# A change to a kernel

A Trainium2 kernel in raw Bass. Each change is traced through the code before it is run; then its result is given, and at the end why.

## The inputs

From the reference program:

~~~python
kernel_name = 'mk_adaln_ffn_d2_seqx_r4_22ac69'
~~~

The reference program's inputs, by name, type and shape:

~~~text
x: float32 [8, 256, 512]
cond_2048: float32 [8, 512]
L0_cond_W_emb: float32 [512, 1024]
L0_cond_b_emb: float32 [1024]
L0_cond_g_norm: float32 [512]
L0_cond_W_qkv: float32 [512, 1536]
L0_cond_g_q: float32 [32]
L0_cond_g_k: float32 [32]
L0_cond_W_out: float32 [512, 512]
L0_ffn_w_up_q: int32 [2048, 512]
L0_ffn_w_up_scale: float32 [2048, 8]
L0_ffn_b_up: float32 [2048]
L0_ffn_w_up_lora_a: float32 [512, 16]
L0_ffn_w_up_lora_b: float32 [16, 2048]
L0_ffn_w_down_q: int32 [512, 2048]
L0_ffn_w_down_scale: float32 [512, 32]
L0_ffn_b_down: float32 [512]
L0_ffn_w_down_lora_a: float32 [2048, 16]
L0_ffn_w_down_lora_b: float32 [16, 512]
L1_cond_coupling: float32 [512, 512]
L1_cond_bias: float32 [512]
L1_ffn_Wr: float32 [512, 8]
L1_ffn_Wg: float32 [8, 512, 352]
L1_ffn_Wu: float32 [8, 512, 352]
L1_ffn_Wd: float32 [8, 352, 512]
L1_ffn_Sg: float32 [512, 1408]
L1_ffn_Su: float32 [512, 1408]
L1_ffn_Sd: float32 [1408, 512]
L1_ffn_Wsg: float32 [512, 1]
~~~

## The kernel

This version passes the check below. Parts that the changes do not touch are left out, as marked.

~~~python
import concourse.bass as bass
from concourse import mybir
from contextlib import ExitStack
F32, F16, BF16, I32 = mybir.dt.float32, mybir.dt.float16, mybir.dt.bfloat16, mybir.dt.int32
ALU = mybir.AluOpType
ACT = mybir.ActivationFunctionType
AX = mybir.AxisListType
P = 128
E1, F1, FS = 8, 352, 1408
LANES = P // E1
TE = F1 // LANES
TS = FS // P
TILES = TE + TS
Q_BITS = 8
B, T, N = 8, 256, 512
NC = N // P
HEADS, DH = 16, 32
HPC = P // DH
H0 = 2048
HC = H0 // P
QBLOCK = 64
R = 16
PIECE = 1024
PIECES = 2 * NC * H0 // PIECE
DT, EPSILON, ALPHA, BETA, CLAMP = 0.01, 0.08, 0.7, 0.8, 20.0
def layer0(nc, dram, xs, wk, w_split):
    ctx = ExitStack()
    with ctx:
        sb = lambda n, s, d=F32: ctx.enter_context(nc.sbuf_tensor(n, s, d))
        sem = lambda n: ctx.enter_context(nc.semaphore(n))
# ... lines 31 to 44 left out
        sq = work[:, 0:1024].rearrange("p (c t) -> p c t", c=NC)
# ... lines 46 to 71 left out
        bank = [ctx.enter_context(nc.psum_tensor(f"l0bank{i}", [P, 512], F32)) for i in range(8)]
# ... lines 73 to 75 left out
        S = {n: sem("l0_" + n) for n in names}
# ... lines 77 to 80 left out
        RELUS = HC // 2
        def ffn_schedule():
            heads, n = [], 4
            for h in range(HEADS):
                k = 2 if h < 12 else 1
                heads.append(list(range(n, n + k)))
                n += k
            assert n == 2 * HC
            return [0, 1], [2, 3], heads
# ... lines 90 to 117 left out
            def load_half(tile, a, reads):
                sp.wait_ge(S["half_read"], reads)
                sp.sem_inc(S["seq"], 1)
                sp.dma_start(half_in[a][:], dram["w_tiles"][bass.ds(tile, 1), :, a * N:(a + 1) * N].rearrange("o p n -> (o p) n")).then_inc(half_loaded[a], 16)
# ... lines 122 to 167 left out
            def link(ins):
                steps[0] += 1
                ins.then_inc(S["gmax"], 1)
                pl.wait_ge(S["gmax"], steps[0])
# ... lines 172 to 205 left out
            def relu(n, j):
                act.wait_ge(S["p_up"], n * RELUS + j + 1)
                for i in range(2):
                    ins = act.activation(hid[:, 2 * j + i, :], D[j % 2][:, i * T:(i + 1) * T], ACT.Relu, bias=b_up[:, 2 * j + i:2 * j + i + 1])
                ins.then_inc(S["a_up"], 1)
# ... lines 211 to 216 left out
                def square(c):
                    act.wait_ge(S["p_qk"], b * NC + c + 1)
                    act.activation(sqh[:, c % 2], G[c % 2][:].rearrange("p (a t) -> p a t", a=2), ACT.Square).then_inc(S["a_sq"], 1)
# ... lines 220 to 304 left out
                def head_norm(c):
                    pe.wait_ge(S["a_sq"], b * NC + c + 1)
                    if c >= 2:
                        pe.wait_ge(S["a_hr"], b * NC + c - 1)
                    mm(Rb[c % 2][:], headones[:], sqh[:, c % 2].rearrange("p a t -> p (a t)"), start=True, stop=True).then_inc(S["p_hr"], 1)
# ... lines 310 to 325 left out
                def scores(h):
                    c, r = h // HPC, DH * (h % HPC)
                    if h == 0:
                        pe.wait_ge(S["d_qk"], b * NC + NC)
                    if h >= 2:
                        pe.wait_ge(S["a_exp"], b * HEADS + h - 1)
                    for qc in range(2):
                        ins = mm(G[h % 2][:, qc * T:(qc + 1) * T], qk[r:r + DH, c, 0, qc * P:(qc + 1) * P], qk[r:r + DH, c, 1, :], start=True, stop=True)
                    ins.then_inc(S["p_s"], 1)
                def transposed(h):
                    pe.wait_ge(S["a_exp"], b * HEADS + h + 1)
                    if h >= 2:
                        pe.wait_ge(S["d_pt"], b * HEADS + h - 1)
                    for kc in range(2):
                        for qc in range(2):
                            ins = nc.tensor.transpose(Rb[h % 2][:, kc * T + qc * P:kc * T + (qc + 1) * P], pr[:, h % 2, qc, kc * P:(kc + 1) * P], ident[:])
                    ins.then_inc(S["p_t"], 1)
                def weighted(h):
                    pe.wait_ge(S["d_pt"], b * HEADS + h + 1)
                    if h == 0:
                        pe.wait_ge(S["a_v"], b * 2 + 2)
                    for qc in range(2):
                        for kc in range(2):
                            ins = mm(Ob[qc][:, h * DH:(h + 1) * DH], prT[:, h % 2, kc, qc * P:(qc + 1) * P], v[:, kc, h * DH:(h + 1) * DH],
                                     start=(kc == 0), stop=(kc == 1))
                    if h == HEADS - 1:
                        ins.then_inc(S["p_pv"], 1)
# ... lines 353 to 390 left out
        def _(dve):
            count = [0]
            def link(ins, at=None):
                count[0] += 1
                ins.then_inc(S["chain"], 1)
                dve.wait_ge(S["chain"], count[0] if at is None else at + count[0])
            dve.wait_ge(S["vec_in"], 48)
            dve.wait_ge(S["mm_ss"], 1)
# ... lines 399 to 404 left out
            KD = 2
            def restore(h):
                u = h % 2
                dmas = [3 if n < PIECES // 2 else 5 for n in range(PIECES)]
                dve.wait_ge(codes_in[u], 16 * sum(dmas[u:h + 1:2]))
                dve.scalar_tensor_tensor(scales[u], codes[u], 7.5, scales[u], ALU.subtract, ALU.mult).then_inc(S["scaled"], 1)
                dve.wait_ge(S["mm_lora"], h + 1)
                dve.wait_ge(S["scaled"], h + 1)
# ... lines 413 to 419 left out
            def second(n, i):
                dve.wait_ge(S["p_dn"], n * 2 + i + 1)
                for c in (2 * i, 2 * i + 1):
                    slot = xv[:, c, bass.ds(n, 1), :].rearrange("p o t -> p (o t)")
                    ins = dve.scalar_tensor_tensor(slot, D[i][:, (c % 2) * T:(c % 2 + 1) * T], bias2[:, c:c + 1], slot, ALU.add, ALU.add)
                ins.then_inc(S["d_x2"], 1)
            def batch(b, ffn):
# ... lines 427 to 438 left out
                def row_max(h):
                    dve.wait_ge(S["p_s"], b * HEADS + h + 1)
                    dve.tensor_reduce(nmax[:, h % 2, :], G[h % 2][:].rearrange("p (a t) -> p a t", a=2), AX.X, ALU.max, negate=True).then_inc(S["d_max"], 1)
                row_max(0)
                for h in range(HEADS):
# ... lines 444 to 465 left out
                for i in range(2):
                    dve.wait_ge(S["p_wo"], b * 2 + i + 1)
                    if i == 0:
                        dve.wait_ge(S["d_ot"], b * 2 + 2)
                    dve.tensor_tensor(x1[:, 2 * i:2 * i + 2, :].rearrange("p a t -> p (a t)"), G[i][:], oT[:, 2 * i:2 * i + 2, :].rearrange("p a t -> p (a t)"), ALU.add).then_inc(S["d_x1"], 1)
                assert count[0] == KD
            batch(0, False)
# ... lines 473 to 476 left out
G = 32
NG = T // G
GT = G * B
W = NC * B
RK = [DT / 2, DT / 2, DT, DT / 6]
SHIFT = 2.0 ** 13
def linear_terms():
    import numpy as np
    q, p, d, q2, q3, q4 = np.eye(6)
    e = EPSILON * BETA
    p2 = p + DT / 2 * e * (q - p)
    p3 = p + DT / 2 * e * (q2 - p2)
    p4 = p + DT * e * (q3 - p3)
    rows = [q + RK[0] * (d - p / BETA), q + RK[1] * (d - p2 / BETA), q + RK[2] * (d - p3 / BETA),
            (-q + q2 + 2 * q3 + q4) / 3 + RK[3] * (d - p4 / BETA),
            (-p + p2 + 2 * p3 + p4) / 3 + RK[3] * e * (q4 - p4)]
    return np.array(rows)
def layer1(nc, dram, xs, wk, w_split, out):
    ctx = ExitStack()
    with ctx:
        sb = lambda n, s, d=F32: ctx.enter_context(nc.sbuf_tensor(n, s, d))
        sem = lambda n: ctx.enter_context(nc.semaphore(n))
        cT = sb("cT", [P, NC, N])
        chi = sb("chi", [P, NC, N], F16)
        clo = sb("clo", [P, NC, N], F16)
        kp = sb("kp", [P, 8])
        b_scan = sb("b_scan1", [P, NC])
        unshift = sb("unshift", [P, NC])
        state = [sb(f"state{s}", [P, W]) for s in range(4)]
        qraw = sb("qraw", [P, W])
        pst = sb("pst", [P, W])
        th = sb("th", [P, NC, 2, B], F16)
        t32 = sb("t32", [P, W])
        sq = sb("sq1", [P, W]); cub = sb("cub", [P, W]); base = sb("base", [P, W]); part = sb("part", [P, W])
        cq, cp, cd = (sb(n, [P, 5, W]) for n in ("coef_q", "coef_p", "coef_d"))
        c2 = sb("coef2", [P, 3, W]); c3 = sb("coef3", [P, 2, W]); c4 = sb("coef4", [P, 2, W])
        A = [sb(f"lin{u}", [P, 5, W]) for u in range(2)]
        md, mp_ = (sb(n, [P, 5, W]) for n in ("from_drive", "from_p"))
        mq = sb("from_q", [P, 4, W])
        ms, ms3, ms4 = (sb(n, [P, r, W]) for n, r in (("from_q2", 3), ("from_q3", 2), ("from_q4", 2)))
        zeros = sb("zeros", [P, 512], BF16)
        trace = sb("trace", [P, NC, G, B])
        qg = sb("qg", [P, NC, GT])
        qh = sb("qh", [P, 2, NC, GT], F16)
# ... lines 521 to 525 left out
        rt = sb("rt", [P, 2, E1 + 1]); top = sb("top", [P, 2, 8]); topi = sb("topi", [P, 2, 8], mybir.dt.uint32); topf = sb("topf", [P, 2, 8])
        ex = sb("ex", [P, 2, E1 + 1]); es = sb("es", [P, 2, 4]); msk = sb("msk", [P, 2, 2, E1]); wide = sb("wide", [P, 2, 2, P])
        neg = sb("neg", [P, 2])
        gates = sb("gates", [P, 2, GT])
        sg = sb("sg", [P, GT]); ha = sb("ha", [P, GT]); hb = sb("hb", [P, GT]); hg = sb("hg", [P, 2, GT])
        oo = sb("oo", [P, NC, G, B])
        pscan = ctx.enter_context(nc.psum_tensor("pscan", [P, NC, 2, B], F32))
        pg = ctx.enter_context(nc.psum_tensor("pg", [P, 512], F32))
        pu = ctx.enter_context(nc.psum_tensor("pu", [P, 512], F32))
        pd = [ctx.enter_context(nc.psum_tensor(f"pd{i}", [P, 512], F32)) for i in range(2)]
        pr_ = ctx.enter_context(nc.psum_tensor("prouter", [P, 512], F32))
        names = ("cin vin eye par mx kps scale_rdy linit coef th_ready t32_ready sq_ready tl_ready ic_ready q_ready clip_ready pclip_ready e_ready "
                 "traced lin_ready copied q_high q_low dchain pchain wg0 wg1 wd0 wd1 up_done dn_done gate_done sg_ready ha_ready hb_ready hid_ready fin out_ready stored "
                 "spseq plseq dveseq rt_mm rt_max rt_exp rt_wide rt_tr gates_ready rchain rachain").split()
        S = {n: sem("l1_" + n) for n in names}
        wsem = [S["wg0"], S["wg1"]]; dsem = [S["wd0"], S["wd1"]]
        block = ctx.enter_context(nc.Block())
        v3 = lambda ap: ap.rearrange("p (c b) -> p c b", b=B)
        xv = xs[:, 0:NC * B * T].rearrange("p (c b t) -> p c b t", c=NC, b=B)
        def drive(t):
            return xs[:, bass.ds(t, NC * B * T)].rearrange("p (c b t) -> p c b t", c=NC, b=B)[:, :, :, 0]
        coefs = linear_terms()
# ... lines 548 to 551 left out
            def group(seg, scan, old):
                if old:
                    last_tile(seg - 1)
                for i in range(2):
                    for u in range(2):
                        step(seg, i, u, G + seg * G + 2 * i + u, scan, True, old)
                with eng.Fori(2, G // 2) as i:
                    for u in range(2):
                        step(seg, i, u, G + seg * G + 2 * i + u, scan, True, old)
# ... lines 561 to 565 left out
        def gate_row(i, u):
            return (i * 3) // 32 if u else (i * 3 - 3) // 32
        @block.sync
        def _(sp):
            sp.dma_start(cT[:], dram["coupling"]).then_inc(S["cin"], 16)
            sp.dma_start(b_scan[:], dram["b_scan"]).then_inc(S["vin"], 16)
            sp.dma_start(wr[:], dram["w_router"]).then_inc(S["vin"], 16)
            sp.dma_start(state[0][:], dram["cond"]).then_inc(S["vin"], 16)
            sp.dma_start(qraw[:], dram["cond"]).then_inc(S["vin"], 16)
            def load_up(tile, slot, done):
                sp.wait_ge(S["up_done"], done)
                sp.sem_inc(S["spseq"], 1)
                sp.dma_start(wgu[:, slot].rearrange("p a h c f -> p (a h c f)"),
                             w_split[bass.ds(tile, 1), :, :].rearrange("o p n -> (o p) n")).then_inc(wsem[slot], 16)
            def load_down(tile, slot, done):
                sp.wait_ge(S["dn_done"], done)
                sp.sem_inc(S["spseq"], 1)
                sp.dma_start(wd[:, slot, :],
                             dram["w_tiles"][bass.ds(tile, 1), :, 2 * N:3 * N].rearrange("o p n -> (o p) n")).then_inc(dsem[slot], 16)
            def store(seg):
                sp.wait_ge(S["out_ready"], seg * NC + NC)
                sp.sem_inc(S["spseq"], 1)
                sp.dma_start(out[:, :, bass.ds(seg * G, G), :], oo[:]).then_inc(S["stored"], 16)
            def group(seg, old):
                done = seg * TILES + 2
# ... lines 591 to 608 left out
        def _(pl):
            pl.memset(ident[:], 0.0).then_inc(S["eye"], 1)
            pl.wait_ge(S["eye"], 1)
            pl.affine_select(out=ident[:], in_=ident[:], compare_op=ALU.not_equal, fill=1.0, base=0,
                             pattern=[[-1, P]], channel_multiplier=1).then_inc(S["eye"], 1)
            for e in range(E1):
                pl.memset(lanes[:, e:e + 1], float(e))
            for r in range(5):
                for tile, col in ((cq, 0), (cp, 1), (cd, 2)):
                    pl.memset(tile[:, r, :], float(coefs[r, col]))
                if r >= 2:
                    pl.memset(c2[:, r - 2, :], float(coefs[r, 3]))
                if r >= 3:
                    pl.memset(c3[:, r - 3, :], float(coefs[r, 4]))
                    pl.memset(c4[:, r - 3, :], float(coefs[r, 5]))
            pl.memset(xs[:, NC * B * T:], 0.0)
            pl.memset(zeros[:], 0.0).then_inc(S["coef"], 1)
            pl.wait_ge(S["mx"], 1)
            pl.partition_all_reduce(kp[:, 1:2], kp[:, 0:1], P, bass.bass_isa.ReduceOp.max).then_inc(S["par"], 1)
            pl.wait_ge(S["coef"], 1)
            rows = lambda ap, n: ap.unsqueeze(1).to_broadcast([P, n, W])
            K = 7
            def next_linear(t, u, k, at, pclips):
                dv = drive(t).unsqueeze(1).to_broadcast([P, 5, NC, B])
                pl.tensor_tensor(md[:].rearrange("p r (c b) -> p r c b", b=B), dv, cd[:].rearrange("p r (c b) -> p r c b", b=B), ALU.mult).then_inc(S["pchain"], 1)
                pl.wait_ge(S["pclip_ready"], pclips)
                pl.tensor_tensor(mp_[:], rows(pst[:], 5), cp[:], ALU.mult).then_inc(S["pchain"], 1)
                pl.wait_ge(S["pchain"], at + k + 2)
                pl.tensor_tensor(A[u][:], md[:], mp_[:], ALU.add).then_inc(S["lin_ready"], 1)
                pl.wait_ge(S["lin_ready"], t + 1)
                pl.sem_inc(S["plseq"], 1)
            next_linear(0, 0, 0, 0, 1)
            def step(seg, i, u, t, scan, tile, old):
                if not scan:
                    return
                at = 2 + t * K
                pl.wait_ge(S["clip_ready"], t + 1)
                pl.tensor_tensor(mq[:], rows(state[0][:], 4), cq[:, 1:5, :], ALU.mult).then_inc(S["pchain"], 1)
                pl.wait_ge(S["pchain"], at + 1)
                pl.tensor_tensor(A[u][:, 1:5, :], A[u][:, 1:5, :], mq[:], ALU.add).then_inc(S["e_ready"], 1)
                pl.wait_ge(S["q_ready"], t * 4 + 2)
                pl.tensor_tensor(ms[:], rows(state[1][:], 3), c2[:], ALU.mult).then_inc(S["pchain"], 1)
                pl.wait_ge(S["e_ready"], t * 3 + 1)
                pl.sem_inc(S["plseq"], 1)
                pl.wait_ge(S["pchain"], at + 2)
                pl.tensor_tensor(A[u][:, 2:5, :], A[u][:, 2:5, :], ms[:], ALU.add).then_inc(S["e_ready"], 1)
                pl.wait_ge(S["q_ready"], t * 4 + 3)
                pl.tensor_tensor(ms3[:], rows(state[2][:], 2), c3[:], ALU.mult).then_inc(S["pchain"], 1)
                pl.wait_ge(S["e_ready"], t * 3 + 2)
                pl.sem_inc(S["plseq"], 1)
                pl.wait_ge(S["pchain"], at + 3)
                pl.tensor_tensor(A[u][:, 3:5, :], A[u][:, 3:5, :], ms3[:], ALU.add).then_inc(S["pchain"], 1)
                pl.wait_ge(S["q_ready"], t * 4 + 4)
                pl.sem_inc(S["plseq"], 1)
                pl.wait_ge(S["pchain"], at + 4)
                pl.tensor_tensor(ms4[:], rows(state[3][:], 2), c4[:], ALU.mult).then_inc(S["pchain"], 1)
                pl.wait_ge(S["pchain"], at + 5)
                pl.tensor_tensor(A[u][:, 3:5, :], A[u][:, 3:5, :], ms4[:], ALU.add).then_inc(S["e_ready"], 1)
                pl.wait_ge(S["e_ready"], t * 3 + 3)
                pl.sem_inc(S["plseq"], 1)
                next_linear(t + 1, 1 - u, 5, at, t + 2)
            walk(pl, step, lambda seg: None)
        @block.scalar
        def _(act):
            act.wait_ge(S["scale_rdy"], 1)
            nc.scalar.preload_act_table_set("exp_and_others")
            def step(seg, i, u, t, scan, tile, old):
                for s in range(4):
                    if scan:
                        src = qraw if s == 0 else state[s]
                        act.wait_ge(S["q_ready"], t * 4 + s + 1)
                        act.activation(th[:, :, 0, :], v3(src[:]), ACT.Tanh).then_inc(S["th_ready"], 1)
                        act.activation(t32[:], src[:], ACT.Tanh).then_inc(S["t32_ready"], 1)
                        if s == 0:
                            act.wait_ge(S["clip_ready"], t + 1)
                        act.activation(sq[:], state[s][:], ACT.Square).then_inc(S["sq_ready"], 1)
                    if tile:
                        at = (i, u, s) if isinstance(i, int) else None
                        if at == (0, 0, 0):
                            act.wait_ge(S["traced"], seg * G + G)
                            act.activation(qg[:], trace[:].rearrange("p c t b -> p c (t b)"), ACT.Copy).then_inc(S["copied"], 1)
                        elif at == (0, 0, 1):
                            act.wait_ge(S["up_done"], seg * TILES + 2)
                            act.activation(qh[:, 0], trace[:].rearrange("p c t b -> p c (t b)"), ACT.Copy, scale=2.0 ** Q_BITS).then_inc(S["q_high"], 1)
                        elif at == (0, 0, 3):
                            act.wait_ge(S["rt_max"], seg + 1)
                            for c in range(2):
                                act.activation(ex[:, c, 0:E1], rt[:, c, 0:E1], ACT.Exp, bias=neg[:, c:c + 1], accum_out=es[:, c, 0:1])
                                ins = act.activation(ex[:, c, E1:E1 + 1], rt[:, c, E1:E1 + 1], ACT.Exp, scale=-1.0)
                            ins.then_inc(S["rt_exp"], 1)
                        if at == (0, 1, 0):
                            silu(seg * TILES)
                        elif s == 2 and (at is None or at[:2] != (0, 0)):
                            silu(seg * TILES + 2 * i + u)
            def silu(n):
                act.wait_ge(S["gate_done"], n + 1)
                act.activation(sg[:], pg[:, 0:GT], ACT.Tanh, scale=wk[:, 3:4]).then_inc(S["sg_ready"], 1)
            walk(act, step, lambda seg: silu(seg * TILES + TILES - 1))
        @block.tensor
        def _(pe):
            mm = nc.tensor.matmul
            pe.wait_ge(S["eye"], 2)
            pe.wait_ge(S["vin"], 64)
            pe.wait_ge(S["scale_rdy"], 1)
            pe.wait_ge(S["coef"], 1)
            pe.sem_inc(S["up_done"], 2)
            pe.sem_inc(S["dn_done"], 2)
            def split_product(dst, slot, a, ks):
                for k in ks:
                    for w, q in ((0, 0), (0, 1), (1, 0)):
                        ins = mm(dst[:, 0:GT], wgu[:, slot, a, w, k, :], qh[:, q, k, :],
                                 start=(k == 0 and w == q), stop=(k == NC - 1 and w == 1))
                return ins
            def gate(slot, n, ks):
                if 0 in ks:
                    pe.wait_ge(wsem[slot], 16 * loads(slot, n))
                    pe.wait_ge(S["ha_ready"], n[0] * TILES + n[1] + 1)
                    pe.wait_ge(S["q_low"], n[0] + 1)
                ins = split_product(pg, slot, 0, ks)
                if NC - 1 in ks:
                    ins.then_inc(S["gate_done"], 1)
            def up(slot, n, ks):
                if 0 in ks:
                    pe.wait_ge(S["hb_ready"], n[0] * TILES + n[1] + 1)
                ins = split_product(pu, slot, 1, ks)
                if NC - 1 in ks:
                    ins.then_inc(S["up_done"], 1)
            def down(slot, seg, j, dloads, ms_):
                if 0 in ms_:
                    pe.wait_ge(S["hid_ready"], seg * TILES + j + 1)
                    pe.wait_ge(dsem[slot], dloads)
                for m in ms_:
                    ins = mm(pd[m // 2][:, (m % 2) * GT:(m % 2 + 1) * GT], wd[:, slot, m * P:(m + 1) * P], hg[:, slot, :],
                             start=False, stop=False, skip_group_check=True)
                if NC - 1 in ms_:
                    ins.then_inc(S["dn_done"], 1)
            def loads(slot, n):
                seg, i = n[0], n[2]
                return seg * (17 if slot == 0 else 16) + i + 1
            def down_loads(u, seg, i):
                return 16 * (seg * 17 + i + 1) if u else 16 * (seg * 16 + i)
            def step(seg, i, u, t, scan, tile, old):
                if tile:
                    n = (seg, 2 * i + u, i)
                    def part(j, ms_):
                        g = seg if j < G // 2 else seg - 1
                        down(j % 2, g, j, down_loads((j + 1) % 2, g, (j + 1) // 2), ms_)
                    slots = [lambda: (down(u, seg, 2 * i + u - 2, None, [3]), gate(u, n, [0, 1])),
                             lambda: (gate(u, n, [2, 3]), up(u, n, [0])),
                             lambda: up(u, n, [1, 2, 3]),
                             lambda: down(1 - u, seg, 2 * i + u - 1, down_loads(u, seg, i), [0, 1, 2])]
                    if isinstance(i, int) and (i, u) == (0, 0):
                        slots = [lambda: (part(TILES - 3, [3]), part(TILES - 2, [0, 1])) if old else None,
                                 lambda: (part(TILES - 2, [2, 3]) if old else None, route(seg)),
                                 lambda: part(TILES - 1, [0, 1, 2]) if old else None,
                                 lambda: (part(TILES - 1, [3]) if old else None, gate(0, n, [0, 1, 2, 3]))]
                    elif isinstance(i, int) and (i, u) == (0, 1):
                        slots = [lambda: up(0, (seg, 0, 0), [0, 1, 2, 3]),
                                 lambda: gate(1, n, [0, 1, 2, 3]),
                                 lambda: (up(1, n, [0, 1, 2, 3]), spread_gates(seg)),
                                 lambda: clear(seg, old)]
                    elif isinstance(i, int) and (i, u) == (1, 0):
                        slots[0] = lambda: (part(0, [0, 1, 2, 3]), gate(0, n, [0, 1]))
                for s in range(4):
                    if scan:
                        pe.wait_ge(S["th_ready"], t * 4 + s + 1)
                        for m in range(NC):
                            for k in range(NC):
                                mm(pscan[:, m, 0, :], clo[:, k, m * P:(m + 1) * P], th[:, k, 0, :], start=(m == 0 and k == 0), stop=False, skip_group_check=True)
                        pe.wait_ge(S["tl_ready"], t * 4 + s + 1)
                        for m in range(NC):
                            for k in range(NC):
                                ins = mm(pscan[:, m].rearrange("p a b -> p (a b)"), chi[:, k, m * P:(m + 1) * P], th[:, k].rearrange("p a b -> p (a b)"),
                                         start=False, stop=(k == NC - 1), skip_group_check=True)
                        ins.then_inc(S["ic_ready"], 1)
                    if tile:
                        slots[s]()
            def route(seg):
                pe.wait_ge(S["copied"], seg + 1)
                for c in range(2):
                    for k in range(NC):
                        ins = mm(pr_[:, 16 * c:16 * c + E1 + 1], qg[:, k, c * P:(c + 1) * P], wr[:, k, :], start=(k == 0), stop=(k == NC - 1))
                ins.then_inc(S["rt_mm"], 1)
            def spread_gates(seg):
                pe.wait_ge(S["rt_wide"], seg + 1)
                for r in range(2):
                    for c in range(2):
                        ins = nc.tensor.transpose(pr_[:, r * GT + c * P:r * GT + (c + 1) * P], wide[:, c, r, :], ident[:])
                ins.then_inc(S["rt_tr"], 1)
            def clear(seg, old):
                if old:
                    pe.wait_ge(S["out_ready"], seg * NC)
                for i in range(2):
                    mm(pd[i][:], zeros[:, 0:P], zeros[:], start=True, stop=False, skip_group_check=True)
            def last_tile(seg):
                n = (seg, TILES - 1, 16)
                gate(0, n, [0, 1, 2, 3])
                up(0, n, [0, 1, 2, 3])
# ... lines 807 to 811 left out
        def _(dve):
            setup = [0]
            def link(ins):
                setup[0] += 1
                ins.then_inc(S["rchain"], 1)
                dve.wait_ge(S["rchain"], setup[0])
            dve.wait_ge(S["cin"], 16)
            dve.tensor_reduce(kp[:, 0:1], cT[:].rearrange("p c n -> p (c n)"), AX.X, ALU.max, apply_absolute_value=True).then_inc(S["mx"], 1)
            dve.wait_ge(S["par"], 1)
            link(dve.tensor_scalar(kp[:, 1:2], kp[:, 1:2], 2.0 ** -100, None, ALU.max))
            ki = kp[:].bitcast(I32)
            link(dve.tensor_scalar(ki[:, 2:3], ki[:, 1:2], 0x7F800000, None, ALU.bitwise_and))
            link(dve.reciprocal(kp[:, 3:4], kp[:, 2:3]))
            link(dve.tensor_scalar(kp[:, 3:4], kp[:, 3:4], SHIFT, None, ALU.mult))
            for s in range(4):
                link(dve.tensor_scalar(kp[:, 4 + s:5 + s], kp[:, 2:3], RK[s] / SHIFT, None, ALU.mult))
            link(dve.tensor_scalar(chi[:], cT[:], kp[:, 3:4], None, ALU.mult))
            link(dve.scalar_tensor_tensor(clo[:], cT[:], kp[:, 3:4], chi[:], ALU.mult, ALU.subtract))
            dve.wait_ge(S["vin"], 64)
            link(dve.tensor_scalar(unshift[:], b_scan[:], -1.0, ALPHA / BETA, ALU.mult, ALU.add))
            dve.tensor_scalar(pst[:], state[0][:], BETA, ALPHA, ALU.mult, ALU.subtract).then_inc(S["pclip_ready"], 1)
            link(dve.tensor_scalar(wk[:, 3:4], wk[:, 1:2], 0.5, None, ALU.mult))
            dve.sem_inc(S["scale_rdy"], 1)
            dve.sem_inc(S["q_ready"], 1)
            dve.sem_inc(S["clip_ready"], 1)
            dve.sem_inc(S["ha_ready"], 1)
            dve.sem_inc(S["hb_ready"], 1)
            dve.sem_inc(S["stored"], 16)
            K = 13
            router = []
            def step(seg, i, u, t, scan, tile, old):
                k = [0]
                def chain(ins, wait=True):
                    k[0] += 1
                    ins.then_inc(S["dchain"], 1)
                    if wait:
                        dve.wait_ge(S["dchain"], t * K + k[0])
# ... lines 849 to 852 left out
                for s in range(4):
# ... lines 854 to 881 left out
                            late.append(lambda: act_gate(seg * TILES + n))
                    if scan:
                        nxt = state[s + 1] if s < 3 else qraw
                        dve.wait_ge(S["t32_ready"], t * 4 + s + 1)
                        dve.tensor_tensor(th[:, :, 1, :], v3(t32[:]), th[:, :, 0, :], ALU.subtract).then_inc(S["tl_ready"], 1)
                        dve.wait_ge(S["sq_ready"], t * 4 + s + 1)
                        chain(dve.scalar_tensor_tensor(cub[:], sq[:], -3.0, state[s][:], ALU.add, ALU.mult), False)
                        for work in gap:
                            work()
                        dve.wait_ge(S["dchain"], t * K + k[0])
                        if s == 0:
                            chain(dve.scalar_tensor_tensor(base[:], cub[:], -RK[s] / 3, state[0][:], ALU.mult, ALU.add))
                            dve.wait_ge(S["lin_ready"], t + 1)
                            chain(dve.tensor_tensor(base[:], base[:], A[u][:, 0, :], ALU.add), False)
                        else:
                            dve.wait_ge(S["e_ready"], t * 3 + s)
                            chain(dve.scalar_tensor_tensor(base[:], cub[:], -RK[s] / 3, A[u][:, s, :], ALU.mult, ALU.add), False)
                        if s == 3:
                            dve.tensor_scalar(pst[:], A[u][:, 4, :], BETA * CLAMP - ALPHA, -BETA * CLAMP - ALPHA, ALU.min, ALU.max).then_inc(S["pclip_ready"], 1)
                        for work in idle:
                            work()
                        dve.wait_ge(S["dchain"], t * K + k[0])
                        dve.wait_ge(S["ic_ready"], t * 4 + s + 1)
                        chain(dve.scalar_tensor_tensor(v3(part[:]), pscan[:, :, 1, :], kp[:, 4 + s:5 + s], v3(base[:]), ALU.mult, ALU.add))
                        dve.scalar_tensor_tensor(v3(nxt[:]), pscan[:, :, 0, :], kp[:, 4 + s:5 + s], v3(part[:]), ALU.mult, ALU.add).then_inc(S["q_ready"], 1)
                        if s == 3:
                            dve.wait_ge(S["q_ready"], t * 4 + 5)
                            dve.tensor_scalar(state[0][:], qraw[:], CLAMP, -CLAMP, ALU.min, ALU.max).then_inc(S["clip_ready"], 1)
                            if at == (0, 0):
                                dve.wait_ge(S["copied"], seg + 1)
                                dve.wait_ge(S["q_high"], seg + 1)
                            dve.tensor_scalar(trace[:, :, bass.ds(2 * i + u, 1), :].rearrange("p c o b -> p c (o b)"), v3(qraw[:]), CLAMP, -CLAMP, ALU.min, ALU.max).then_inc(S["traced"], 1)
                    else:
                        for work in gap + idle:
                            work()
                    for work in late:
                        work()
            def act_gate(n, at_once=False):
                if at_once:
                    dve.wait_ge(S["hb_ready"], n + 1)
                dve.wait_ge(S["sg_ready"], n + 1)
                dve.scalar_tensor_tensor(ha[:], sg[:], 1.0, pg[:, 0:GT], ALU.add, ALU.mult).then_inc(S["ha_ready"], 1)
            def hidden_up(seg, j, at_once=False):
                n = seg * TILES + j
                if at_once and not (isinstance(n, int) and n == 0):
                    dve.wait_ge(S["hid_ready"], n)
                dve.wait_ge(S["up_done"], n + 3)
                dve.wait_ge(S["ha_ready"], n + 2)
                dve.scalar_tensor_tensor(hb[:], pu[:, 0:GT], wk[:, 1:2], ha[:], ALU.mult, ALU.mult).then_inc(S["hb_ready"], 1)
            def hidden_gate(seg, j, slot, row):
                n = seg * TILES + j
                dve.wait_ge(S["hb_ready"], n + 2)
                dve.wait_ge(S["dn_done"], n + 2 if isinstance(j, int) and j == 0 else n + 1)
                g = gates[:, bass.ds(row, 1), :].rearrange("p o t -> p (o t)") if not isinstance(row, int) else gates[:, row, :]
                dve.scalar_tensor_tensor(hg[:, slot, :], hb[:], wk[:, 1:2], g, ALU.mult, ALU.mult).then_inc(S["hid_ready"], 1)
            def low_parts(seg):
                dve.wait_ge(S["q_high"], seg + 1)
                dve.scalar_tensor_tensor(qh[:, 1], trace[:].rearrange("p c t b -> p c (t b)"), 2.0 ** Q_BITS, qh[:, 0], ALU.mult, ALU.subtract).then_inc(S["q_low"], 1)
            def sums(seg, c):
                dve.wait_ge(S["dn_done"], seg * TILES + TILES + 2)
                dve.wait_ge(S["stored"], 16 * seg + 16)
                dve.scalar_tensor_tensor(oo[:, c], pd[c // 2][:, (c % 2) * GT:(c % 2 + 1) * GT].rearrange("p (t b) -> p t b", b=B), unshift[:, c:c + 1],
                                         xv[:, c, :, bass.ds(seg * G, G)].rearrange("p b t -> p t b"), ALU.add, ALU.add).then_inc(S["out_ready"], 1)
            RL = 10
            def route(seg):
                k = [0]
                base_ = setup[0]
                def chain(ins, wait=True):
                    k[0] += 1
                    ins.then_inc(S["rchain"], 1)
                    if wait:
                        dve.wait_ge(S["rchain"], base_ + seg * RL + k[0])
                def largest():
                    dve.wait_ge(S["rt_mm"], seg + 1)
                    chain(dve.tensor_copy(rt[:], pr_[:, 0:32].rearrange("p (c e) -> p c e", c=2)[:, :, 0:E1 + 1]))
                    dve.sem_inc(S["dveseq"], 1)
                    for c in range(2):
                        ins = dve.max(top[:, c, :], rt[:, c, 0:E1])
                    chain(ins)
                    dve.sem_inc(S["dveseq"], 1)
                    for c in range(2):
                        dve.max_index(topi[:, c, :], top[:, c, :], rt[:, c, 0:E1])
                    dve.tensor_scalar(neg[:], top[:, :, 0:1].rearrange("p c o -> p (c o)"), -1.0, None, ALU.mult).then_inc(S["rt_max"], 1)
                def chosen():
                    dve.wait_ge(S["rt_max"], seg + 1)
                    chain(dve.tensor_copy(topf[:], topi[:]))
                    for c in range(2):
                        ins = dve.tensor_scalar(msk[:, c, 0, :], lanes[:], topf[:, c, 0:1], None, ALU.is_equal)
                    chain(ins)
                    for c in range(2):
                        ins = dve.scalar_tensor_tensor(msk[:, c, 1, :], lanes[:], topf[:, c, 1:2], msk[:, c, 0, :], ALU.is_equal, ALU.add)
                    chain(ins)
                def weights():
                    dve.wait_ge(S["rt_exp"], seg + 1)
                    chain(dve.tensor_scalar(es[:, :, 1:2], es[:, :, 0:1], 2.0, None, ALU.mult), False)
                    chain(dve.tensor_scalar(es[:, :, 2:3], ex[:, :, E1:E1 + 1], 1.0, 2.0, ALU.add, ALU.mult))
                    chain(dve.reciprocal(es[:, :, 1:3], es[:, :, 1:3]))
                    for c in range(2):
                        ins = dve.scalar_tensor_tensor(msk[:, c, 0, :], msk[:, c, 1, :], es[:, c, 1:2], ex[:, c, 0:E1], ALU.mult, ALU.mult)
                    chain(ins)
                def widened():
                    for c in range(2):
                        dve.tensor_copy(wide[:, c, 0, :].rearrange("p (e r) -> p e r", r=LANES), msk[:, c, 0, :].unsqueeze(2).to_broadcast([P, E1, LANES]))
                        ins = dve.tensor_copy(wide[:, c, 1, :], es[:, c, 2:3].to_broadcast([P, P]))
                    ins.then_inc(S["rt_wide"], 1)
                def spread():
                    dve.wait_ge(S["rt_tr"], seg + 1)
                    chain(dve.tensor_copy(gates[:].rearrange("p a t -> p (a t)"), pr_[:]))
                    dve.sem_inc(S["dveseq"], 1)
                    assert k[0] == RL, k
                return [largest, chosen, weights, widened, spread]
            def last_tile(seg):
                hidden_up(seg, TILES - 2)
                hidden_gate(seg, TILES - 2, 1, 1)
                act_gate(seg * TILES + TILES - 1)
# ... lines 997 to 1001 left out
def build(nc, dram, out):
    w_split = nc.dram_tensor("w_split", (TILES, P, 4 * N), F16, kind="Internal").ap()
    with nc.sbuf_tensor("xs", [P, NC * B * T + T], F32) as xs, nc.sbuf_tensor("wk", [P, 4], F32) as wk:
        layer0(nc, dram, xs, wk, w_split)
        layer1(nc, dram, xs, wk, w_split, out)
def arranged(inputs, np):
    g = lambda n: np.asarray(inputs[n])
    rows = lambda a: a.reshape(a.shape[0] // P, P, *a.shape[1:])
    part = lambda a: np.moveaxis(rows(a), 0, 1)
    up_q, dn_q = g("L0_ffn_w_up_q").T, g("L0_ffn_w_down_q").T
    a = {
# ... lines 1013 to 1017 left out
        "vecs": np.concatenate([part(g("cond_2048").T).reshape(P, NC * B), part(g("L0_cond_b_emb")), part(g("L0_cond_g_norm")),
                                part(g("L0_ffn_b_up")), np.tile(g("L0_cond_g_q"), HPC)[:, None], np.tile(g("L0_cond_g_k"), HPC)[:, None]], 1),
        "b_dn": part(g("L0_ffn_b_down")), "b_scan": part(g("L1_cond_bias")),
    }
    def columns(e, s):
        mixed = g(e).reshape(E1, N, TE, LANES).transpose(2, 1, 0, 3).reshape(TE, NC, P, P)
        shared = g(s).reshape(NC, P, TS, P).transpose(2, 0, 1, 3)
        return np.concatenate([mixed, shared], 0).transpose(0, 2, 1, 3).reshape(TILES, P, N)
# ... lines 1026 to 1031 left out
def kernel(**inputs):
# ... lines 1033 to 1038 left out
    for name, a in arranged(inputs, _np).items():
        arrays[f"in_{name}"] = a
        dram[name] = nc.dram_tensor(f"in_{name}", a.shape, _mybir.dt.from_np(a.dtype), kind="ExternalInput").ap()
    out = nc.dram_tensor("out", (P, NC, T, B), _mybir.dt.float32, kind="ExternalOutput").ap()
# ... lines 1043 to 1046 left out
~~~

## The check

Each version is built for the chip and then run in the instruction-level simulator with its race detector on. The run must end, and the outputs must be finite and agree with the reference within bounds. A version can fail by a data race, a semaphore race, a deadlock, NaN or inf, wrong values, a read of memory that it has not written, or a refusal by the build. The simulator fills memory that was never written with NaN and refuses most reads of bytes that still belong to an earlier tile.

## Change 1, to the kernel above

~~~diff
--- before.py
+++ after.py
@@ -499,7 +499,7 @@
         cT = sb("cT", [P, NC, N])
         chi = sb("chi", [P, NC, N], F16)
         clo = sb("clo", [P, NC, N], F16)
-        kp = sb("kp", [P, 8])
+        kp = sb("kp", [P, 12])
         b_scan = sb("b_scan1", [P, NC])
         unshift = sb("unshift", [P, NC])
         state = [sb(f"state{s}", [P, W]) for s in range(4)]
@@ -507,7 +507,7 @@
         pst = sb("pst", [P, W])
         th = sb("th", [P, NC, 2, B], F16)
         t32 = sb("t32", [P, W])
-        sq = sb("sq1", [P, W]); cub = sb("cub", [P, W]); base = sb("base", [P, W]); part = sb("part", [P, W])
+        sq = sb("sq1", [P, W]); cub = sb("cub", [P, W])
         cq, cp, cd = (sb(n, [P, 5, W]) for n in ("coef_q", "coef_p", "coef_d"))
         c2 = sb("coef2", [P, 3, W]); c3 = sb("coef3", [P, 2, W]); c4 = sb("coef4", [P, 2, W])
         A = [sb(f"lin{u}", [P, 5, W]) for u in range(2)]
@@ -529,7 +529,7 @@
         gates = sb("gates", [P, 2, GT])
         sg = sb("sg", [P, GT]); ha = sb("ha", [P, GT]); hb = sb("hb", [P, GT]); hg = sb("hg", [P, 2, GT])
         oo = sb("oo", [P, NC, G, B])
-        pscan = ctx.enter_context(nc.psum_tensor("pscan", [P, NC, 2, B], F32))
+        pscan = ctx.enter_context(nc.psum_tensor("pscan", [P, 3, NC, B], F32))
         pg = ctx.enter_context(nc.psum_tensor("pg", [P, 512], F32))
         pu = ctx.enter_context(nc.psum_tensor("pu", [P, 512], F32))
         pd = [ctx.enter_context(nc.psum_tensor(f"pd{i}", [P, 512], F32)) for i in range(2)]
@@ -614,13 +614,15 @@
             for e in range(E1):
                 pl.memset(lanes[:, e:e + 1], float(e))
             for r in range(5):
-                for tile, col in ((cq, 0), (cp, 1), (cd, 2)):
-                    pl.memset(tile[:, r, :], float(coefs[r, col]))
+                unit = RK[r] if r < 4 else 1.0
+                pl.memset(cq[:, r, :], float(coefs[r, 0] * RK[3] / unit))
+                for tile, col in ((cp, 1), (cd, 2)):
+                    pl.memset(tile[:, r, :], float(coefs[r, col] / unit))
                 if r >= 2:
-                    pl.memset(c2[:, r - 2, :], float(coefs[r, 3]))
+                    pl.memset(c2[:, r - 2, :], float(coefs[r, 3] * RK[0] / unit))
                 if r >= 3:
-                    pl.memset(c3[:, r - 3, :], float(coefs[r, 4]))
-                    pl.memset(c4[:, r - 3, :], float(coefs[r, 5]))
+                    pl.memset(c3[:, r - 3, :], float(coefs[r, 4] * RK[1] / unit))
+                    pl.memset(c4[:, r - 3, :], float(coefs[r, 5] * RK[2] / unit))
             pl.memset(xs[:, NC * B * T:], 0.0)
             pl.memset(zeros[:], 0.0).then_inc(S["coef"], 1)
             pl.wait_ge(S["mx"], 1)
@@ -637,6 +639,7 @@
                 pl.tensor_tensor(A[u][:], md[:], mp_[:], ALU.add).then_inc(S["lin_ready"], 1)
                 pl.wait_ge(S["lin_ready"], t + 1)
                 pl.sem_inc(S["plseq"], 1)
+            pl.wait_ge(S["scale_rdy"], 1)
             next_linear(0, 0, 0, 0, 1)
             def step(seg, i, u, t, scan, tile, old):
                 if not scan:
@@ -677,19 +680,20 @@
                     if scan:
                         src = qraw if s == 0 else state[s]
                         act.wait_ge(S["q_ready"], t * 4 + s + 1)
-                        act.activation(th[:, :, 0, :], v3(src[:]), ACT.Tanh).then_inc(S["th_ready"], 1)
-                        act.activation(t32[:], src[:], ACT.Tanh).then_inc(S["t32_ready"], 1)
+                        unit = kp[:, 7:8] if s == 0 else kp[:, 3 + s:4 + s]
+                        act.activation(th[:, :, 0, :], v3(src[:]), ACT.Tanh, scale=unit).then_inc(S["th_ready"], 1)
+                        act.activation(t32[:], src[:], ACT.Tanh, scale=unit).then_inc(S["t32_ready"], 1)
                         if s == 0:
                             act.wait_ge(S["clip_ready"], t + 1)
-                        act.activation(sq[:], state[s][:], ACT.Square).then_inc(S["sq_ready"], 1)
+                        act.activation(sq[:], state[s][:], ACT.Square, scale=unit).then_inc(S["sq_ready"], 1)
                     if tile:
                         at = (i, u, s) if isinstance(i, int) else None
                         if at == (0, 0, 0):
                             act.wait_ge(S["traced"], seg * G + G)
-                            act.activation(qg[:], trace[:].rearrange("p c t b -> p c (t b)"), ACT.Copy).then_inc(S["copied"], 1)
+                            act.activation(qg[:], trace[:].rearrange("p c t b -> p c (t b)"), ACT.Identity, scale=kp[:, 7:8]).then_inc(S["copied"], 1)
                         elif at == (0, 0, 1):
                             act.wait_ge(S["up_done"], seg * TILES + 2)
-                            act.activation(qh[:, 0], trace[:].rearrange("p c t b -> p c (t b)"), ACT.Copy, scale=2.0 ** Q_BITS).then_inc(S["q_high"], 1)
+                            act.activation(qh[:, 0], trace[:].rearrange("p c t b -> p c (t b)"), ACT.Identity, scale=kp[:, 10:11]).then_inc(S["q_high"], 1)
                         elif at == (0, 0, 3):
                             act.wait_ge(S["rt_max"], seg + 1)
                             for c in range(2):
@@ -774,11 +778,11 @@
                         pe.wait_ge(S["th_ready"], t * 4 + s + 1)
                         for m in range(NC):
                             for k in range(NC):
-                                mm(pscan[:, m, 0, :], clo[:, k, m * P:(m + 1) * P], th[:, k, 0, :], start=(m == 0 and k == 0), stop=False, skip_group_check=True)
+                                mm(pscan[:, 0, m, :], clo[:, k, m * P:(m + 1) * P], th[:, k, 0, :], start=(m == 0 and k == 0), stop=False, skip_group_check=True)
                         pe.wait_ge(S["tl_ready"], t * 4 + s + 1)
                         for m in range(NC):
                             for k in range(NC):
-                                ins = mm(pscan[:, m].rearrange("p a b -> p (a b)"), chi[:, k, m * P:(m + 1) * P], th[:, k].rearrange("p a b -> p (a b)"),
+                                ins = mm(pscan[:, 0:2, m, :], chi[:, k, m * P:(m + 1) * P], th[:, k],
                                          start=False, stop=(k == NC - 1), skip_group_check=True)
                         ins.then_inc(S["ic_ready"], 1)
                     if tile:
@@ -818,18 +822,30 @@
             dve.wait_ge(S["cin"], 16)
             dve.tensor_reduce(kp[:, 0:1], cT[:].rearrange("p c n -> p (c n)"), AX.X, ALU.max, apply_absolute_value=True).then_inc(S["mx"], 1)
             dve.wait_ge(S["par"], 1)
-            link(dve.tensor_scalar(kp[:, 1:2], kp[:, 1:2], 2.0 ** -100, None, ALU.max))
+            link(dve.tensor_scalar(kp[:, 1:2], kp[:, 1:2], 2.0 ** -60, None, ALU.max))
             ki = kp[:].bitcast(I32)
             link(dve.tensor_scalar(ki[:, 2:3], ki[:, 1:2], 0x7F800000, None, ALU.bitwise_and))
             link(dve.reciprocal(kp[:, 3:4], kp[:, 2:3]))
             link(dve.tensor_scalar(kp[:, 3:4], kp[:, 3:4], SHIFT, None, ALU.mult))
             for s in range(4):
                 link(dve.tensor_scalar(kp[:, 4 + s:5 + s], kp[:, 2:3], RK[s] / SHIFT, None, ALU.mult))
+            link(dve.tensor_scalar(kp[:, 8:9], kp[:, 3:4], CLAMP / RK[3], None, ALU.mult))
+            link(dve.tensor_scalar(kp[:, 9:10], kp[:, 3:4], -CLAMP / RK[3], None, ALU.mult))
+            link(dve.tensor_scalar(kp[:, 10:11], kp[:, 7:8], 2.0 ** Q_BITS, None, ALU.mult))
+            link(dve.tensor_scalar(kp[:, 11:12], kp[:, 2:3], 1 / SHIFT, None, ALU.mult))
             link(dve.tensor_scalar(chi[:], cT[:], kp[:, 3:4], None, ALU.mult))
             link(dve.scalar_tensor_tensor(clo[:], cT[:], kp[:, 3:4], chi[:], ALU.mult, ALU.subtract))
+            dve.wait_ge(S["coef"], 1)
+            for tile in (cp, cd):
+                link(dve.tensor_scalar(tile[:, 0:4, :], tile[:, 0:4, :], kp[:, 3:4], None, ALU.mult))
+            for tile, row in ((cq, 4), (c2, 2), (c3, 1), (c4, 1)):
+                link(dve.tensor_scalar(tile[:, row, :], tile[:, row, :], kp[:, 11:12], None, ALU.mult))
             dve.wait_ge(S["vin"], 64)
             link(dve.tensor_scalar(unshift[:], b_scan[:], -1.0, ALPHA / BETA, ALU.mult, ALU.add))
-            dve.tensor_scalar(pst[:], state[0][:], BETA, ALPHA, ALU.mult, ALU.subtract).then_inc(S["pclip_ready"], 1)
+            link(dve.tensor_scalar(pst[:], state[0][:], BETA, ALPHA, ALU.mult, ALU.subtract))
+            for q in (state[0], qraw):
+                link(dve.tensor_scalar(q[:], q[:], kp[:, 3:4], 1 / RK[3], ALU.mult, ALU.mult))
+            dve.sem_inc(S["pclip_ready"], 1)
             link(dve.tensor_scalar(wk[:, 3:4], wk[:, 1:2], 0.5, None, ALU.mult))
             dve.sem_inc(S["scale_rdy"], 1)
             dve.sem_inc(S["q_ready"], 1)
@@ -837,7 +853,7 @@
             dve.sem_inc(S["ha_ready"], 1)
             dve.sem_inc(S["hb_ready"], 1)
             dve.sem_inc(S["stored"], 16)
-            K = 13
+            K = 8
             router = []
             def step(seg, i, u, t, scan, tile, old):
                 k = [0]
@@ -885,32 +901,29 @@
                         dve.wait_ge(S["t32_ready"], t * 4 + s + 1)
                         dve.tensor_tensor(th[:, :, 1, :], v3(t32[:]), th[:, :, 0, :], ALU.subtract).then_inc(S["tl_ready"], 1)
                         dve.wait_ge(S["sq_ready"], t * 4 + s + 1)
-                        chain(dve.scalar_tensor_tensor(cub[:], sq[:], -3.0, state[s][:], ALU.add, ALU.mult), False)
+                        chain(dve.scalar_tensor_tensor(cub[:], sq[:], -3.0 - 3 / RK[0] if s == 0 else -3.0, state[s][:], ALU.add, ALU.mult), False)
                         for work in gap:
                             work()
                         dve.wait_ge(S["dchain"], t * K + k[0])
                         if s == 0:
-                            chain(dve.scalar_tensor_tensor(base[:], cub[:], -RK[s] / 3, state[0][:], ALU.mult, ALU.add))
                             dve.wait_ge(S["lin_ready"], t + 1)
-                            chain(dve.tensor_tensor(base[:], base[:], A[u][:, 0, :], ALU.add), False)
                         else:
                             dve.wait_ge(S["e_ready"], t * 3 + s)
-                            chain(dve.scalar_tensor_tensor(base[:], cub[:], -RK[s] / 3, A[u][:, s, :], ALU.mult, ALU.add), False)
+                        chain(dve.scalar_tensor_tensor(pscan[:, 2], v3(cub[:]), -RK[s - 1] / 3, v3(A[u][:, s, :]), ALU.mult, ALU.add), False)
                         if s == 3:
                             dve.tensor_scalar(pst[:], A[u][:, 4, :], BETA * CLAMP - ALPHA, -BETA * CLAMP - ALPHA, ALU.min, ALU.max).then_inc(S["pclip_ready"], 1)
                         for work in idle:
                             work()
                         dve.wait_ge(S["dchain"], t * K + k[0])
                         dve.wait_ge(S["ic_ready"], t * 4 + s + 1)
-                        chain(dve.scalar_tensor_tensor(v3(part[:]), pscan[:, :, 1, :], kp[:, 4 + s:5 + s], v3(base[:]), ALU.mult, ALU.add))
-                        dve.scalar_tensor_tensor(v3(nxt[:]), pscan[:, :, 0, :], kp[:, 4 + s:5 + s], v3(part[:]), ALU.mult, ALU.add).then_inc(S["q_ready"], 1)
+                        dve.tensor_reduce(nxt[:], pscan[:].rearrange("p a c b -> p (c b) a"), AX.X, ALU.add).then_inc(S["q_ready"], 1)
                         if s == 3:
                             dve.wait_ge(S["q_ready"], t * 4 + 5)
-                            dve.tensor_scalar(state[0][:], qraw[:], CLAMP, -CLAMP, ALU.min, ALU.max).then_inc(S["clip_ready"], 1)
+                            dve.tensor_scalar(state[0][:], qraw[:], kp[:, 8:9], kp[:, 9:10], ALU.min, ALU.max).then_inc(S["clip_ready"], 1)
                             if at == (0, 0):
                                 dve.wait_ge(S["copied"], seg + 1)
                                 dve.wait_ge(S["q_high"], seg + 1)
-                            dve.tensor_scalar(trace[:, :, bass.ds(2 * i + u, 1), :].rearrange("p c o b -> p c (o b)"), v3(qraw[:]), CLAMP, -CLAMP, ALU.min, ALU.max).then_inc(S["traced"], 1)
+                            dve.tensor_scalar(trace[:, :, bass.ds(2 * i + u, 1), :].rearrange("p c o b -> p c (o b)"), v3(qraw[:]), kp[:, 8:9], kp[:, 9:10], ALU.min, ALU.max).then_inc(S["traced"], 1)
                     else:
                         for work in gap + idle:
                             work()
@@ -936,7 +949,7 @@
                 dve.scalar_tensor_tensor(hg[:, slot, :], hb[:], wk[:, 1:2], g, ALU.mult, ALU.mult).then_inc(S["hid_ready"], 1)
             def low_parts(seg):
                 dve.wait_ge(S["q_high"], seg + 1)
-                dve.scalar_tensor_tensor(qh[:, 1], trace[:].rearrange("p c t b -> p c (t b)"), 2.0 ** Q_BITS, qh[:, 0], ALU.mult, ALU.subtract).then_inc(S["q_low"], 1)
+                dve.scalar_tensor_tensor(qh[:, 1], trace[:].rearrange("p c t b -> p c (t b)"), kp[:, 10:11], qh[:, 0], ALU.mult, ALU.subtract).then_inc(S["q_low"], 1)
             def sums(seg, c):
                 dve.wait_ge(S["dn_done"], seg * TILES + TILES + 2)
                 dve.wait_ge(S["stored"], 16 * seg + 16)
~~~

### Trace

1. The hunks in order.
- `kp` grows from 8 to 12 columns; `base` and `part` go.
- `pscan` changes from [P, NC, 2, B] to [P, 3, NC, B]: 96 fp32, 384 bytes a partition, one bank.
- Pool memsets of `cq, cp, cd, c2, c3, c4` are rescaled by RK ratios.
- Pool waits `scale_rdy >= 1` before the first `next_linear`.
- ACT: Tanh and Square take a `kp` column as scale; the two Copy reads of `trace` become Identity with `kp[:, 7:8]` and `kp[:, 10:11]`.
- PE: outputs become `pscan[:, 0, m, :]` and `pscan[:, 0:2, m, :]`.
- DVE setup: `kp[:, 8:12]` written, coefficient tiles and `state[0]`, `qraw` scaled in place, `pclip_ready` raised by `sem_inc`; K goes from 13 to 8.
- DVE step: the linear-plus-cubic term is written into `pscan[:, 2]`; one `tensor_reduce` replaces two reads; clamps use `kp[:, 8:10]`.
- `low_parts` uses `kp[:, 10:11]`.

2. Setup order. Are the new `kp` columns written before use? Columns 8, 9 come from column 3, column 10 from column 7, column 11 from column 2, each under `link`, and all before `dve.sem_inc(S["scale_rdy"], 1)`. ACT starts with `act.wait_ge(S["scale_rdy"], 1)`. DVE scales `cp, cd, cq, c2, c3, c4` after `dve.wait_ge(S["coef"], 1)`, raised by the last Pool memset. Pool reads `cd` first in `next_linear`, now behind the new `scale_rdy` wait. A cycle? Pool raises `coef` and then `par` before it waits on `scale_rdy`; DVE needs only those two and the DMA semaphores. No cycle. `pclip_ready` is raised after the linked writes of `pst`, `state[0]` and `qraw`, so the value 1 still means `pst` is complete.

3. The `dchain` count. Old code per step: s = 0 gave `cub`, two `base` writes and `part`, 4; s = 1..3 gave 3 each; total 13, equal to the old K. New code: `cub` and `pscan[:, 2]` per s, 2 × 4 = 8, equal to the new K. At t = 0, s = 3 the second wait is `dchain >= 8`; at t = 1, s = 0 the first is `>= 9`. The `gap`, `idle` and `late` lists are built in lines left out of `step`; the count of 13 leaves no room for a `chain` call there.

4. Arithmetic. Let S = `kp3` = SHIFT / `kp2`, and u_s = `kp[4+s]` = RK[s] / S. The PSUM product is S × (C·tanh). The stored `state[s+1]` is q / u_s, and `state[0]`, `qraw` are q / u_3, set by `kp[:, 3:4]` times `1 / RK[3]`. ACT takes `kp7` for s = 0 and `kp[3+s]` = u_(s-1) otherwise, which restores the true q. The cubic term must be S × (q − q³/3) = −(S/3)·q·(q² − 3). With stored state qS / RK[s-1], the factor is −RK[s-1]/3, and for s = 0 Python's `RK[-1]` is RK[3], matching. The extra q / u_0 = qS / RK[0] for s = 0 comes from the constant −3/RK[0]: (−3/RK[0]) × (qS/RK[3]) × (−RK[3]/3) = qS / RK[0]. Rows 0..3 of `cp, cd` carry S / RK[r]; `cq` carries RK[3]/RK[r]; row 4 is in true units, with `cq[4]`, `c2[2]`, `c3[1]`, `c4[1]` times 1/S from `kp11`. `c2` index 2, `c3` and `c4` index 1 are row r = 4. The clamp is ±CLAMP·S/RK[3]. The units agree throughout.

5. PE output pattern. `pscan[:, 0:2, m, :]` addresses columns 8m..8m+7 and 32+8m..32+8m+7. The first `clo` matmul has `start=True` for m = 0, k = 0; the Trainium skill, PSUM — Partial Sum Buffer, states that such a matmul clears the written-bits of the whole bank but no data, and that VectorE writes leave the bits alone. Plane 0 is overwritten then accumulated, plane 1 is overwritten at k = 0 of the `chi` loop, and plane 2 (columns 64..95) is never addressed by PE. The reduce input `p (c b) a` has c step 8 and b step 1, which merge into 32 columns, with a stepping 32. All three planes are written before it: planes 0 and 1 by `ic_ready`, plane 2 by the `dchain` wait. DVE writes fp32 to PSUM, a 4-byte type.

6. The new DVE write into the `pscan` bank. Run t = 0, s = 0. PE waits `th_ready >= 1` and issues 16 `clo` matmuls, waits `tl_ready >= 1` and issues 16 `chi` matmuls, the last with `then_inc(S["ic_ready"], 1)`. DVE writes `th[:, :, 1, :]` with `then_inc(S["tl_ready"], 1)`, which releases the `chi` matmuls. It then waits `sq_ready >= 1`, writes `cub`, waits `dchain >= 1` and `lin_ready >= 1`, and issues `scalar_tensor_tensor(pscan[:, 2], ...)`. The line `dve.wait_ge(S["ic_ready"], t * 4 + s + 1)` comes only after that write.

7. Does any earlier wait order the write behind the matmuls? `sq_ready` comes from ACT, which in scan steps without tile work waits only on `q_ready` and `clip_ready`. `lin_ready` and `e_ready` come from Pool, which waits on `pclip_ready`, `clip_ready`, `q_ready` and its own chain. `dchain` is DVE's own. None depends on the matmuls of this sub-step. In the other direction, PE waits on `th_ready` and `tl_ready`, both raised before the write. So the DVE write of columns 64..95 and the PE writes of columns 0..63 are unordered, on all 128 partitions of one 2 KiB bank. The old code wrote this term to `base` in SBUF and touched `pscan` only after `ic_ready`. The same skill page states that two engines on one bank and quadrant collide even at disjoint columns, and that guarding goes by bank, not by address. This recurs at every sub-step: t = 100, s = 2 needs `ic_ready >= 403` but waits only `e_ready >= 302` before the write; the last step has the same shape. At t = 0 the `gap` list is left out, but the printed waits give no edge from PE.

8. Remaining places. The reduce at sub-step s against the next matmuls: it raises `q_ready`, ACT waits on it and raises `th_ready`, PE waits on that; ordered. The next write to `pscan[:, 2]` follows `t32_ready`, which follows the same `q_ready`; ordered. The removed `part` chain carried only a DVE self-wait, replaced by the `dchain` wait before the reduce. Pool reads of `state[1..3]` still end before their rewrite, since `e_ready` for t·3+3 is awaited at s = 3. `cub` is rewritten only after the second `dchain` wait of the previous sub-step. Pointer scalars `kp[:, 8:9]` and `kp[:, 9:10]` share the dtype fp32.

9. Weighing. Counts, units and setup order close. The strided matmul output is a small risk at build, with no printed rule against it followed to a failure. The unordered DVE write into the bank that PE is writing exists on every schedule from t = 0, s = 0, and is met before any output is compared. The forecast is a data race in the form of a PSUM bank conflict on `pscan`.

Verdict before the run: it fails with a data race (chance of passing: 14 in 100).

### Result

The version failed with a data race.

~~~text
PsumBankConflict: PSUM bank conflict (core 0): DVE WRITE(pscan) and the earlier PE WRITE(pscan) both use PSUM bank 0, partitions 0-31, and nothing orders them: the earlier instruction is PE instruction #2976 and engine DVE is only synchronized with PE instructions through #2944.
Prior Instruction I-3879 :  PE Matmult out=[dt.float32@pscan_set+24:[[96, 128], [32, 2], [1, 8]]] in=[dt.float16@th_set+48:[[64, 128], [1, 16]], dt.float16@chi_set+1920:[[2048, 128], [1, 128]]] start_tensor_calc=False stop_tensor_calc=True tile_size=(128, 128) tile_position=(0, 0)  update:S[l1_ic_ready]++1
Current Instruction I-6865 : DVE TensorScalarPtr wait:S[l1_lin_ready]>=R[DVE_tmp_6862] out=[dt.float32@pscan_set+64:[[96, 128], [1, 32]]] in=[dt.float32@cub_set:[[32, 128], [1, 32]], -0.0005555555555555556, dt.float32@lin0_set:[[160, 128], [1, 32]]] op0=AluOpType.mult reverse0=False op1=AluOpType.add reverse1=False apply_transpose=False is_tensor_scalar_addr=False is_scalar_tensor_tensor=True is_tensor_tensor_scan=False negate_second_output=False  update:S[l1_dchain]++1
~~~

## Trying a fix

Steps 6 and 7 found this: DVE I-6865 writes `pscan` at +64 after waiting only on `l1_lin_ready`, while PE I-3879 (#2976) writes bank 0. DVE is synchronized only through #2944. The write needs `ic_ready` first, after `idle`, whose work likely feeds PE.

~~~diff
--- before.py
+++ after.py
@@ -910,11 +910,10 @@
                         else:
                             dve.wait_ge(S["e_ready"], t * 3 + s)
-                        chain(dve.scalar_tensor_tensor(pscan[:, 2], v3(cub[:]), -RK[s - 1] / 3, v3(A[u][:, s, :]), ALU.mult, ALU.add), False)
                         if s == 3:
                             dve.tensor_scalar(pst[:], A[u][:, 4, :], BETA * CLAMP - ALPHA, -BETA * CLAMP - ALPHA, ALU.min, ALU.max).then_inc(S["pclip_ready"], 1)
                         for work in idle:
                             work()
-                        dve.wait_ge(S["dchain"], t * K + k[0])
                         dve.wait_ge(S["ic_ready"], t * 4 + s + 1)
+                        chain(dve.scalar_tensor_tensor(pscan[:, 2], v3(cub[:]), -RK[s - 1] / 3, v3(A[u][:, s, :]), ALU.mult, ALU.add))
                         dve.tensor_reduce(nxt[:], pscan[:].rearrange("p a c b -> p (c b) a"), AX.X, ALU.add).then_inc(S["q_ready"], 1)
                         if s == 3:
~~~

`ic_ready` orders the plane 2 write behind the matmuls, and the chained wait orders the reduce behind that write. The next matmuls follow through `q_ready` and `th_ready`. The count stays 8. The `ic_ready` wait keeps its place after `idle`, so no new deadlock is expected. `A[u]` is not rewritten before `clip_ready`. What remains is a fault hidden behind the first, most likely in the scaled values. Chance of passing: 85 in 100.

The patched version passed the check.

The pass confirms that plane 2, written behind `ic_ready`, removes the conflict. The patched version was not run on a chip. It cures the fault and gives up the overlap of that write with the matmuls. The try's "waiting only on `l1_lin_ready`" is false: `t32_ready`, `sq_ready` and `dchain` come before it. That `idle` feeds PE was a guess, since the lines that fill `idle` are left out. "`A[u]` is not rewritten" holds for row s; Pool still updates higher rows.

## Why change 1 failed

The deciding rule, from the Trainium skill, PSUM — Partial Sum Buffer, and applied by the message alike: two engines must not access one bank and quadrant unordered, even at disjoint columns. Before the change the term went to `base` in SBUF, and DVE touched `pscan` only behind `ic_ready`. On a chip an overlap gives status 1004 and a mostly dropped DVE write (not run).

The trace in hindsight. Steps 6 and 7 decided it, by the real cause. Step 7's "waits only `e_ready >= 302` before the write" is false: at t = 100, s = 2 DVE also waits `t32_ready >= 403`, `sq_ready >= 403` and `dchain >= 805`; none comes from PE. Its "recurs at every sub-step" rested on the left-out `gap` work. Step 9's start at t = 0, s = 0 is confirmed for s = 0; t is not printed, since the message compares `l1_lin_ready` with a register. The strided matmul doubt is settled for the build: the printed PE instruction carries `[32, 2], [1, 8]`. The patched version keeps K = 8 and the rescaled units, which supports steps 3 and 4.

To carry over. When an intermediate moves from SBUF into a PSUM tensor that matmuls also write, compute its bank and check that its write is ordered against the matmuls, after them or before them, or lies in another bank or another quadrant; disjoint columns of one bank and quadrant do not separate two engines.
